# A change to a kernel

A Trainium2 kernel in raw Bass. Each change is traced through the code before it is run; then its result is given, and at the end why.

## The kernel

This version passes the check below. Parts that the changes do not touch are left out, as marked.

~~~python
from contextlib import ExitStack
import concourse.bass as bass
from concourse import mybir
F32 = mybir.dt.float32
F32R = mybir.dt.float32r
I32 = mybir.dt.int32
BF16 = mybir.dt.bfloat16
ALU = mybir.AluOpType
ACT = mybir.ActivationFunctionType
AX_X = mybir.AxisListType.X
P = 128
LN_EPS = 1e-5
ATTN_LN_EPS = 1e6
FEAT_EPS = 1e-6
def decoder(nc, x, ctxT, WqT, WkT, Wv, Wo, omegaT, W1, b1, W2, b2, gamma, beta,
            xWqT, xbq, xWkT, xbk, xWvT, xbv, WgT, E1, E3, E2, out):
    NSEQ, S, D = x.shape
    DC = D // P
    TS = S // P
    NT = NSEQ * TS
    DH, M = omegaT.shape
    H = D // DH
    FF = W1.shape[1]
    FC = FF // P
    NE = WgT.shape[1]
    INTER = E1.shape[2]
    IR = INTER - P
    LO = 64
    TOPK = 2
    SLOT_TILES = NT * TOPK + NE
# ... lines 31 to 35 left out
    ATW = S + P
    assert DC == 2 and TS == 2 and H * P == 512 and M == P and FC == 8
    assert SLOT_TILES <= P and SLOT_TILES % 16 == 0 and IR <= LO and LO + IR <= P
    RW = D + 16
    EXPERT_ROWS = NT * P
    ROW_TILES = NE * NT + 1
# ... lines 42 to 56 stand in the diff
    ADDING = 3
    SURE = SLOT_TILES - GB
    TILES = (NASSIGN + NE * (P - 1)) // P
    LEFT = TILES - SURE
    assert LEFT == GB - 1
    out_rows = out.rearrange("b s d -> (b s) d")
    out_v = out_rows.rearrange("(t p) d -> p t d", p=P)
    with ExitStack() as stack:
        def sb(name, shape, dt=F32):
            return stack.enter_context(nc.sbuf_tensor(name, shape, dt))
        def sem(name):
            return stack.enter_context(nc.semaphore(name))
# ... lines 69 to 80 left out
        before = sb("before", [P, P])
# ... lines 82 to 92 left out
        zero_rows = sb("zero_rows", [P, TS * RW])
# ... lines 94 to 124 left out
        first_round = sb("first_round", [16, GB, GB])
        early_scope = ExitStack()
        def sb1(name, shape, dt=F32, scope=early_scope):
            return scope.enter_context(nc.sbuf_tensor(name, shape, dt))
# ... lines 129 to 132 left out
        X = sb1("X", [P, NT, D])
# ... lines 134 to 140 left out
        up_cols = NE * 2 * INTER
        assert 2 * up_cols <= attn_cols
        w1 = cut(pair("w1", DC * FF), "p (c n) -> p c n", c=DC)
        hT = cut(pair("hT", DC * S), "p (c s) -> p c s", c=DC)
        w2 = cut(pair("w2", FC * D), "p (c n) -> p c n", c=FC)
        hidden_cols = 2 * (DC * FF + DC * S)
        freed_cols = attn_cols + hidden_cols + 2 * FC * D
        assert 3 * up_cols <= attn_cols + hidden_cols
        with ExitStack() as raw_scope:
# ... lines 150 to 168 stand in the diff
        xn3, xn3T = (sb1(n, [P, TS, D])[:, :, :] for n in ("xn3", "xn3T"))
        xn_attn = sb1("xn_attn", [P, TS * TOPK * RW])
        xn_next, xn = (xn_attn[:, n * TS * D:(n + 1) * TS * D].rearrange("p (t d) -> p t d", t=TS) for n in range(2))
        xrow_full = pr
        nat_q, nat_k = xn3T, pr
        bk_rows = xn3.rearrange("p t d -> p (t d)")[:, 0:DC * P].rearrange("p (c s) -> p c s", c=DC)
        relu_v1 = sb1("relu_v1", [P, 4 * S + TS * H * V1W])
        relu = relu_v1[:, 0:4 * S].rearrange("p (a b s) -> p a b s", a=2, b=2)
        v1 = relu_v1[:, 4 * S:].rearrange("p (t h d) -> p t h d", t=TS, h=H)
        assert TS * TOPK * RW <= 4 * S + TS * H * V1W
        rows_cross = xn_attn[:, :].rearrange("p (t j w) -> p t j w", t=TS, j=TOPK)
# ... lines 180 to 199 stand in the diff
            place[0] += n
            return narrow[:, place[0] - n:place[0]]
        PER = 16 // GB
        hid = carve(2 * 2 * P).rearrange("p (u i) -> p u i", u=2)
        xg = carve(GB * RW).rearrange("p (u w) -> p u w", u=GB)
        edge = carve(2 * RW).rearrange("p (o w) -> p o w", o=2)
        edge_row = carve(2 * SLOT_TILES)[0:1].rearrange("p (o t) -> p o t", o=2)
# ... lines 207 to 219 stand in the diff
        em_loaded, e2_loaded = sem("em_loaded"), sem("e2_loaded")
        part_loaded, part_hi_ready, part_lo_ready, parts_kept = (sem(n) for n in (
            "part_loaded", "part_hi_ready", "part_lo_ready", "parts_kept"))
# ... lines 223 to 227 left out
        split_hi, split_lo, pool_split_lo, b1_ps, b1_ready = (sem(n) for n in (
# ... lines 229 to 247 left out
        wo_ps, y_ready = sem("wo_ps"), sem("y_ready")
        zT_ps, hT_ready = sem("zT_ps"), sem("hT_ready")
        w1_ps, relu_ready, fT_ready = sem("w1_ps"), sem("relu_ready"), sem("fT_ready")
        w2_ps, xb2_ready, x1_ready = sem("w2_ps"), sem("xb2_ready"), sem("x1_ready")
        xn2T_ps, xn2T_ready = sem("xn2T_ps"), sem("xn2T_ready")
        q_ps, qT_ready = sem("q_ps"), sem("qT_ready")
        score_ps, snmax_ready, pr_ready, rsum_ready = (sem(n) for n in (
            "score_ps", "snmax_ready", "pr_ready", "rsum_ready"))
        v2_ps, v2_ready, prT_ps, prT_ready = sem("v2_ps"), sem("v2_ready"), sem("prT_ps"), sem("prT_ready")
# ... lines 257 to 270 left out
        scattered = [sem(f"scattered{u}") for u in range(GB)]
# ... lines 272 to 275 left out
        x2_stored, gates_ready, may_add = (sem(n) for n in (
# ... lines 277 to 279 left out
        N_ATTN_SPLIT = 6
        N_DVE_SPLIT = N_ATTN_SPLIT + 6
        N_POOL_SPLIT = 3
        def buffer_of(r):
            return max(0, r - (NSEQ - 3)) if isinstance(r, int) else 0
        def hold(eng, s, value):
            eng.wait_ge(s, value)
            eng.sem_inc(held)
        def in_turns(eng, turn):
# ... lines 289 to 295 stand in the diff
            turn(NSEQ + 1, None, None, NSEQ - 1, NSEQ - 2, None)
            turn(NSEQ + 2, None, None, None, NSEQ - 1, None)
        def in_groups(step, eng, begin=None):
            for u in range(GB):
                step(u, u, False)
            with eng.Fori(0, (SLOT_TILES // GB - 2) // 2) as g:
# ... lines 302 to 307 left out
            for u in range(LEFT):
                step(SURE + u, u, True)
        def first(n):
# ... lines 311 to 321 stand in the diff
            def load(dst, src, s):
                sp.dma_start(dst, src).then_inc(s, 16)
            def load_x(n):
                if not first(n):
                    sp.wait_ge(x_loaded, n * 16)
                sp.dma_start(X[:, tiles_of(n), :], x_v[:, tiles_of(n), :]).then_inc(x_loaded, 16)
            load_x(0)
            for n, w in enumerate((WqT, WkT)):
                load(raw_wT[:, n * H * D:(n + 1) * H * D].rearrange("p (h d) -> p h d", h=H),
# ... lines 331 to 339 left out
            load(b2_sb[:, :], b2.partition_broadcast(P), ffn_loaded)
            load(raw_xq[:, :, :], xWqT.rearrange("(c p) n -> p c n", p=P), cross_loaded)
            load(raw_xk[:, :, :], xWkT.rearrange("(c p) n -> p c n", p=P), cross_loaded)
            load(raw_xv[:, :, :], xWvT.rearrange("(c p) n -> p c n", p=P), cross_loaded)
            load(bq_sb[:, :], xbq, cross_loaded)
            load(bk_sb[:, :], xbk, cross_loaded)
            load(bv_sb[:, :], xbv.partition_broadcast(P), cross_loaded)
            load(wg_sb[:, :, :], WgT.rearrange("(c p) n -> p c n", p=P), cross_loaded)
# ... lines 348 to 376 stand in the diff
                    if not (isinstance(b, int) and b == NSEQ - 1):
# ... lines 378 to 389 stand in the diff
            sp.wait_ge(x2_stored, 16 * NSEQ)
            sp.wait_ge(zeroed, 16 * (NSEQ + 1))
            sp.wait_ge(plan_ready, 1)
            tiles = [tile_of(s) for s in range(3)]
            sp.wait_ge(placed, NSEQ * 16 * TOPK * TS)
            for s in range(GB):
                tile = tiles[s] if s < len(tiles) else tile_of(s)
                sp.dma_start(xg[:, s, :], row_tiles[:, bass.ds(tile, 1), :].rearrange("p t w -> p (t w)"))\
# ... lines 398 to 403 left out
            def slot_tiles(s, u, last):
                if isinstance(s, int) and s == 1:
                    sp.wait_ge(ranges_ready, 1)
# ... lines 407 to 421 left out
                sp.sem_inc(may_add)
            for u in range(GB):
                sp.wait_ge(scattered[u], 16)
            in_groups(slot_tiles, sp)
        @block.gpsimd
        def _(pool):
# ... lines 428 to 446 left out
            for c in (place0[:, :], carry[:, 0, :]):
                pool.iota(c, pattern=[[NT * P, NE]], base=0, channel_multiplier=0, **fl).then_inc(const_ready, 1)
            pool.iota(row_no[:, :], pattern=[[P, NT]], base=-NT * P, channel_multiplier=1, **fl).then_inc(const_ready, 1)
            pool.iota(round_of[:, :].rearrange("p (g u) -> p g u", u=GB), pattern=[[16, SLOT_TILES // GB], [0, GB]],
                      base=16, channel_multiplier=0, **fl).then_inc(const_ready, 1)
            pool.memset(zero_rows[:, :], 0.0).then_inc(const_ready, 1)
            pool.memset(rows[:, :, :, D + 2:RW], 0.0).then_inc(const_ready, 1)
# ... lines 454 to 463 left out
            def add_bias(seq, row, after, done):
                hold(pool, after, seq + 1)
                xs = X[:, tiles_of(seq), :]
                pool.tensor_tensor(xs, xs, row[:, :].unsqueeze(1).broadcast_to([P, TS, D]), ALU.add).then_inc(done, 1)
            def split_ctx(seq):
# ... lines 469 to 471 left out
                pool.tensor_tensor(ctx[1], ctx_raw, ctx[0].bitcast(F32), ALU.subtract).then_inc(ctx_ready, 1)
# ... lines 473 to 498 left out
            def keep_rows(r):
                kept = (rows, rows_cross, rows_last)[buffer_of(r)]
                if not first(r) and not buffer_of(r):
                    hold(pool, placed, r * 16 * TOPK * TS)
                elif buffer_of(r) == 1:
                    pool.wait_ge(zT_ps, NSEQ)
# ... lines 505 to 510 left out
            def store_rows(r):
                kept = (rows, rows_cross, rows_last)[buffer_of(r)]
# ... lines 513 to 516 left out
                for j in range(TOPK):
                    for t in range(TS):
                        pool.indirect_dma_start(row_dram, bass.IndirectOffsetOnAxis(place_i[:, buffer_of(r), j, t:t + 1], 0),
                                                kept[:, t, j, :], None).then_inc(placed, 16)
            def turn(i, a, f, b, r, nxt):
# ... lines 522 to 527 left out
                if first(i):
                    for c in range(2):
                        half = slice(c * FC // 2, (c + 1) * FC // 2)
                        pool.wait_ge(split_hi, N_ATTN_SPLIT + 2 + (c + 1))
                        pool.tensor_tensor(w2[1][:, half, :], raw_w2[:, half, :], w2[0][:, half, :].bitcast(F32),
                                           ALU.subtract).then_inc(pool_split_lo, 1)
# ... lines 534 to 536 left out
                if isinstance(i, int) and i == 1:
                    pool.wait_ge(pool_split_lo, N_POOL_SPLIT)
                    pool.wait_ge(split_lo, N_DVE_SPLIT)
                    pool.wait_ge(b1_ps, 1)
                    split_ctx(0)
                last_ffn = isinstance(i, int) and i == NSEQ
                last_cross = isinstance(i, int) and i == NSEQ + 1
# ... lines 544 to 549 stand in the diff
                        split_ctx(b + 1)
                if r is not None:
                    keep_rows(r)
# ... lines 553 to 561 stand in the diff
                    root(3, b, eps_ln)
                if r is not None and not last_ffn:
                    store_rows(r)
                if f is not None:
                    root(2, f, eps_ln)
                if last_ffn:
                    root(3, b, eps_ln)
                if a is not None:
                    root(1, a, eps_attn)
# ... lines 571 to 608 stand in the diff
            pool.wait_ge(placed, NSEQ * 16 * TOPK * TS)
            for o in range(2):
                pool.indirect_dma_start(edge[:, o, :], None, row_dram, bass.IndirectOffsetOnAxis(edge_i[:, o:o + 1], 0))\
                    .then_inc(edges_loaded, 16)
            def scatter(s, u):
                hold(pool, sidx_ready, s + 1)
                hold(pool, yg_ready, s + 1)
                hold(pool, may_add, s + 1)
                pool.indirect_dma_start(out_rows, bass.IndirectOffsetOnAxis(sidx[:, u:u + 1], 0), yg[:, u, :], None,
                                        bounds_check=NT * P - 1, oob_is_err=False, compute_op=ALU.add).then_inc(scattered[u], 16)
            in_groups(lambda s, u, last: scatter(s, u), pool)
        @block.tensor
        def _(pe):
# ... lines 622 to 626 left out
            def turn_tiles(bank, src):
                for c in range(DC):
                    for t in range(TS):
                        lo = c * S + t * P
# ... lines 631 to 650 left out
            def fuse(n):
                for c in range(DC):
                    for h in range(H):
                        lo = n * H * D + h * D + c * P
# ... lines 655 to 662 left out
            def turn_cross_weights():
                pe.wait_ge(cross_loaded, 16 * 7)
                for bank, raw in ((6, raw_xq), (7, raw_xk)):
                    for e in range(DC):
                        for c in range(DC):
                            lo = e * D + c * P
# ... lines 669 to 700 left out
            def turn(i, a, f, b, r, nxt):
                last_ffn = isinstance(i, int) and i == NSEQ
# ... lines 703 to 708 left out
                def ffn_in(g, bank):
# ... lines 710 to 713 left out
                    last.then_inc(w1_ps, 1)
                if a is not None:
                    if first(a):
                        pe.wait_ge(split_lo, 4)
# ... lines 718 to 720 left out
                if b is not None:
                    pe.wait_ge(ctx_ready, b + 1)
                    if not last_ffn:
                        by_token(7, ctx, xwv).then_inc(v2_ps, 1)
# ... lines 725 to 747 left out
                if f is not None:
                    if first(f):
                        pe.wait_ge(split_lo, N_DVE_SPLIT)
# ... lines 751 to 754 left out
                if b is not None:
# ... lines 756 to 764 left out
                    last.then_inc(score_ps, 1)
# ... lines 766 to 778 left out
                if a is not None:
                    if f is not None:
                        pe.wait_ge(relu_ready, f * 4 + 2)
                    if first(a):
                        pe.wait_ge(split_lo, N_ATTN_SPLIT)
# ... lines 784 to 789 left out
                if last_ffn:
                    by_token(6, ctx, xwv).then_inc(v2_ps, 1)
# ... lines 792 to 807 left out
                if last_ffn:
                    ffn_out(1, 0, FC).then_inc(w2_ps, 1)
# ... lines 810 to 831 left out
                if a is not None:
                    pe.wait_ge(qpT_ready, a + 1)
                    pe.wait_ge(kpT_ready, a + 1)
                    for h in range(H):
                        mm(ps[:, h, 0:S], kpT[:, h, 0:P], qpT[:, h, :])
                        mm(ps[:, h, S:ATW], kpT[:, h, P:S], qpT[:, h, P:S]).then_inc(aT_ps, 1)
# ... lines 838 to 859 left out
                if first(i):
                    turn_cross_weights()
                    beta_w1(4, FC).then_inc(b1_ps, 1)
# ... lines 863 to 869 left out
                if f is not None and not last_ffn:
                    ffn_out(1, FC - 2, FC).then_inc(w2_ps, 1)
                if b is not None and not last_ffn:
                    router(b, 6)
                if a is not None:
                    pe.wait_ge(attnT_ready, a + 1)
                    by_token(3, attnT, wo).then_inc(wo_ps, 1)
# ... lines 877 to 882 left out
            fuse(1)
            in_turns(pe, turn)
            keep_clock(2, 9)
# ... lines 886 to 892 stand in the diff
                e = expert_at.pop(u, None)
                if e is None:
                    e = nc.values_load_multi_w_load_instructions(
                        expert_i[0:1, bass.ds(s, 1)], engines=[mybir.EngineType.PE], min_val=0, max_val=NE - 1,
                        skip_runtime_bounds_check_because="VectorE limits the expert numbers to 0..NE-1")[1][0]
                if keep:
# ... lines 899 to 905 left out
            def up(s, u):
                e = expert_of(s, u, True)
                def part(x_part, w, c, start, stop):
# ... lines 909 to 924 left out
            def down(s, u):
# ... lines 926 to 929 left out
                def part(hid_part, c, w, rows, start, stop):
# ... lines 931 to 937 left out
                part(1, 1, e2b, LO + IR, False, True).then_inc(e2_ps, 1)
# ... lines 939 to 942 left out
            def slot_tiles(s, u, last):
# ... lines 944 to 948 left out
                if isinstance(s, int) and s == 3:
                    pe.wait_ge(edges_read, 1)
                if not (last and u + 2 >= LEFT):
                    turn_rows(s + 2, (u + 2) % GB)
# ... lines 953 to 959 stand in the diff
            in_groups(slot_tiles, pe, expert_at.clear)
            down(TILES - 1, LEFT - 1)
        @block.scalar
        def _(act):
            def copy(out_, in_):
                return act.activation(out_, in_, ACT.Copy)
            def bank(n):
                return ps[:, n, :].rearrange("p (a b) -> p a b", a=2)
            def copy_next(a):
                act.wait_ge(xnT_ps, a + 1)
                copy(xnT[0], bank(5)).then_inc(xnT_hi, 1)
# ... lines 971 to 976 left out
            for w, raw in ((wv, raw_v), (wo, raw_o)):
                copy(w[0], raw[:, :, :]).then_inc(split_hi, 1)
# ... lines 979 to 985 left out
            for c in range(2):
                half = slice(c * FC // 2, (c + 1) * FC // 2)
                copy(w2[0][:, half, :], raw_w2[:, half, :]).then_inc(split_hi, 1)
            def copy_router_rows(b, bank_no):
                act.wait_ge(xn3T_ps, b + 1)
                copy(xn3T, bank(bank_no)).then_inc(xn3T_ready, 1)
            def turn(i, a, f, b, r, nxt):
                last_ffn = isinstance(i, int) and i == NSEQ
# ... lines 994 to 1009 left out
                def hidden(g, bank_no):
                    act.wait_ge(w1_ps, f * 4 + (g + 1))
# ... lines 1012 to 1020 left out
                def values(seq, bank_no):
                    act.wait_ge(v2_ps, seq + 1)
                    copy(v2[0], bank(bank_no)).then_inc(v2_hi, 1)
                if b is not None:
                    act.wait_ge(xn2T_ps, b + 1)
                    copy(xn2T[0], bank(6)).then_inc(xn2T_hi, 1)
# ... lines 1027 to 1031 left out
                if f is not None:
                    act.wait_ge(zT_ps, f + 1)
                    copy(hT[0], bank(4)).then_inc(hT_hi, 1)
# ... lines 1035 to 1045 left out
                if first(i):
                    act.wait_ge(cross_loaded, 16 * 7)
                    copy(xwv[0], raw_xv[:, :, :]).then_inc(split_hi, 1)
                if f is not None:
                    if first(f):
                        act.wait_ge(split_lo, N_DVE_SPLIT)
# ... lines 1052 to 1086 left out
                if b is not None:
                    act.wait_ge(prT_ps, b + 1)
                    copy(prT[0], bank(7)).then_inc(prT_hi, 1)
                if last_ffn or last_cross:
                    choice_counts(r)
                if a is not None:
                    for n in range(2):
                        act.wait_ge(qpT_ps, a * 2 + (n + 1))
# ... lines 1095 to 1104 stand in the diff
                    copy_router_rows(b, 7)
                if a is not None:
                    act.wait_ge(attnT_ps, a + 1)
                    copy(attnT[0], bank(2)).then_inc(attnT_hi, 1)
                if nxt is not None:
                    copy_next(nxt)
                if first(i):
                    for n, nat in enumerate((nat_q, nat_k)):
                        act.wait_ge(cross_w_ps, n + 1)
                        copy(nat, bank(6 + n)).then_inc(cross_w_ready, 1)
# ... lines 1115 to 1122 left out
            def rows_hi(s, u):
                act.wait_ge(xgT_ps, s + 1)
                copy(xgT[0][:, u % 2], ps[:, u % 2, 0:D].rearrange("p (c s) -> p c s", c=DC)).then_inc(xgT_hi, 1)
# ... lines 1126 to 1132 left out
            def gate_half(s, u):
# ... lines 1134 to 1136 left out
                act.activation(silu[:, u % 2, :], ps[:, 2 + u % 2, 0:INTER], ACT.Silu).then_inc(silu_ready, 1)
# ... lines 1138 to 1143 left out
            def rows_out(s, u):
                if not (isinstance(s, int) and s < GB):
                    act.wait_ge(scattered[u], (s - u) * PER + 16)
# ... lines 1147 to 1166 left out
            for u in range(GB):
                act.wait_ge(scattered[u], 16 * (SLOT_TILES // GB + int(u < LEFT)))
        @block.vector
        def _(dve):
# ... lines 1171 to 1189 left out
            def rest(dst, whole, hi, waits, value, done):
                dve.wait_ge(waits, value)
                dve.tensor_tensor(dst, whole, hi.bitcast(F32), ALU.subtract).then_inc(done, 1)
            def rest_biased(dst, whole, bias, hi, waits, value, done):
# ... lines 1194 to 1204 left out
            def rest_fused(n, w):
                for c in range(DC):
                    dve.wait_ge(split_hi, 2 + 2 * n + c + 1)
                    dve.scalar_tensor_tensor(w[1][:, c, :], ps[:, 2 * n + c, :], PROJ_SCALE,
                                             w[0][:, c, :].bitcast(F32), ALU.mult, ALU.subtract).then_inc(split_lo, 1)
            for n, (w, raw) in enumerate(((wv, raw_v), (wo, raw_o))):
                rest(w[1], raw[:, :, :], w[0], split_hi, n + 1, split_lo)
            rest_fused(0, wq)
            rest_next(0)
            rest_fused(1, wk)
            for c in range(DC):
# ... lines 1216 to 1226 stand in the diff
                def then(ins):
                    step[0] += 1
                    ins.then_inc(chosen, 1)
                    dve.wait_ge(chosen, r * CHOICE_STEPS + step[0])
# ... lines 1231 to 1241 left out
            def gates(r):
# ... lines 1243 to 1248 left out
                kept = (rows, rows_cross, rows_last)[buffer_of(r)]
# ... lines 1250 to 1274 left out
            def first_sum(f):
                dve.wait_ge(w2_ps, f + 1)
# ... lines 1277 to 1281 left out
            def turn(i, a, f, b, r, nxt):
                last_ffn = isinstance(i, int) and i == NSEQ
# ... lines 1284 to 1304 left out
                if last_cross:
                    dve.wait_ge(xn2_ready, b + 1)
                    dve.tensor_tensor(X[:, tiles_of(b), :], X[:, tiles_of(b), :],
                                      bv_sb[:, :].unsqueeze(1).broadcast_to([P, TS, D]), ALU.add).then_inc(xbv_ready, 1)
# ... lines 1309 to 1319 left out
                if b is not None:
# ... lines 1321 to 1328 left out
                    dve.wait_ge(score_ps, b + 1)
                    dve.tensor_reduce(smax[:, :], bank(7), AX_X, ALU.max, negate=True).then_inc(shifted, 1)
                    dve.wait_ge(shifted, b * 4 + 3)
                    dve.tensor_tensor(row_max_of[:, :], smax[:, :], row_bias[:, :], ALU.subtract).then_inc(shifted, 1)
# ... lines 1333 to 1394 left out
                if b is not None:
                    hold(dve, x2_ready, b + 1)
                    ln_stats(3, b, lambda t: x_tile(b, t))
                if last_cross:
                    place_own(r)
                if nxt is not None:
                    dve.wait_ge(xn_kept, nxt)
# ... lines 1402 to 1412 stand in the diff
                    dve.wait_ge(num_ps, a + 1)
                    dve.tensor_scalar(den[:, :, :], num[:, :, :, DH], FEAT_EPS, None, ALU.add).then_inc(den_ready, 1)
                    dve.wait_ge(den_ready, a + 1)
                    dve.reciprocal(rden[:, :, :], den[:, :, :]).then_inc(rden_ready, 1)
                    dve.wait_ge(rden_ready, a + 1)
# ... lines 1418 to 1426 stand in the diff
                if f is not None and not last_ffn:
                    first_sum(f)
                if b is not None and not last_ffn:
                    logits_in(b, 6)
                if a is not None:
                    dve.wait_ge(wo_ps, a + 1)
# ... lines 1433 to 1438 left out
                if first(i):
                    dve.wait_ge(b1_ps, 1)
                    dve.tensor_tensor(b1_sb[:, :], ps[:, 4, 0:FC], b1_sb[:, :], ALU.add).then_inc(b1_ready, 1)
                    dve.wait_ge(cross_w_ps, 3)
                    for row, at in ((bg_sb, slice(D, D + DC)), (brow_sb, slice(D + DC, D + DC + TS)), (wrow, slice(0, D))):
                        dve.tensor_scalar(row[:, :], ps[:, 7, at], SCORE_SCALE, None, ALU.mult).then_inc(split_lo, 1)
                    dve.wait_ge(split_hi, N_ATTN_SPLIT + 6)
                    dve.scalar_tensor_tensor(xwq[1], bank(6), SCORE_SCALE, xwq[0].bitcast(F32),
                                             ALU.mult, ALU.subtract).then_inc(split_lo, 1)
# ... lines 1448 to 1454 left out
            while n < NE:
                dst = cbufs[0]
# ... lines 1457 to 1474 left out
            dve.tensor_scalar(expert_i[:, :], ps[0:1, 1, 0:SLOT_TILES], float(NE - 1), None, ALU.min).then_inc(plan_ready, 1)
# ... lines 1476 to 1502 left out
            def rows_in(s, u):
                dve.wait_ge(xgT_hi, s + 1)
                dve.tensor_tensor(xgT[1][:, u % 2], ps[:, u % 2, 0:D].rearrange("p (c s) -> p c s", c=DC),
                                  xgT[0][:, u % 2].bitcast(F32), ALU.subtract).then_inc(xgT_ready, 1)
            def product(s, u):
# ... lines 1508 to 1510 left out
                dve.tensor_tensor(hid[:, u % 2, P + LO:LO + INTER], ps[:, 2 + u % 2, INTER + P:2 * INTER],
                                  silu[:, u % 2, P:INTER], ALU.mult).then_inc(hid_ready, 1)
            def hidden_in(s, u):
                dve.wait_ge(hidT_hi, s + 1)
                dve.tensor_tensor(hidT[1][:, u % 2], ps[:, 4 + u % 2, 0:2 * P].rearrange("p (c s) -> p c s", c=2),
                                  hidT[0][:, u % 2].bitcast(F32), ALU.subtract).then_inc(hidT_ready, 1)
# ... lines 1517 to 1577 left out
~~~

## The check

Each version is built for the chip and then run in the instruction-level simulator with its race detector on. The run must end, and the outputs must be finite and agree with the reference within bounds. A version can fail by a data race, a semaphore race, a deadlock, NaN or inf, wrong values, a read of memory that it has not written, or a refusal by the build. The simulator fills memory that was never written with NaN and refuses most reads of bytes that still belong to an earlier tile.

## Change 1, to the kernel above

~~~diff
--- before.py
+++ after.py
@@ -42,15 +42,12 @@
     row_dram = nc.dram_tensor("expert_rows", (ROW_TILES * P, RW), F32, kind="Internal").ap()
     row_tiles = row_dram.rearrange("(t p) w -> p t w", p=P)
     row_bands = row_dram[0:NE * EXPERT_ROWS, :].rearrange("(e k p q) w -> p k e (q w)", e=NE, k=NSEQ, p=P)
-    PARTS, FIRST_PART = 11, 4
-    PART = NE * D * INTER // (P * PARTS)
-    assert P * PARTS * PART == NE * D * INTER and FIRST_PART + PARTS == NSEQ - 1
-    def in_parts(w):
-        return w.rearrange("e a b -> (e a b)").rearrange("(p k n) -> p k n", p=P, k=PARTS)
-    expert_raw = (E1, E3, E2)
-    expert_hi, expert_lo = (tuple(nc.dram_tensor(f"{n}_{part}", w.shape, F32R, kind="Internal").ap()
-                                  for n, w in (("expert_up", E1), ("expert_gate", E3), ("expert_down", E2)))
-                            for part in ("hi", "lo"))
+    UP = DC * 2 * INTER
+    up_hi_dram, up_lo_dram = (nc.dram_tensor(f"expert_up_{part}", (P, DC, NE, 2 * INTER), F32R, kind="Internal").ap()
+                              for part in ("hi", "lo"))
+    down_hi_dram, down_lo_dram = (nc.dram_tensor(f"expert_down_{part}", (P, NE, D), F32R, kind="Internal").ap()
+                                  for part in ("hi", "lo"))
+    rest_dram = nc.dram_tensor("expert_down_rest", (LO + IR, NE, D), F32R, kind="Internal").ap()
     x_v = x.rearrange("b (t p) d -> p (b t) d", p=P)
     ctx_v = ctxT.rearrange("b (c p) s -> p b c s", p=P)
     GB = 8
@@ -150,19 +147,19 @@
             raw_wT = sb1("raw_wT", [DH, 2 * H * D + M], F32, raw_scope)
             raw_v, raw_o = (sb1(f"raw_{n}", [P, DC, D], F32, raw_scope) for n in "vo")
             raw_w1 = sb1("raw_w1", [P, DC, FF], F32, raw_scope)
-            raw_xq = sb1("raw_xq", [P, DC, D], F32, raw_scope)
         fT = cut(pair("fT", FC * S), "p (f s) -> p f s", f=FC)
-        part_raw = sb1("part_raw", [P, 3, PART])
-        part_hi2 = sb1("part_hi2", [P, PART], F32R)
+        part_raw = sb1("part_raw", [P, UP + 2 * D])
+        part_rest_hi = sb1("part_rest_hi", [P, D], F32R)
         xwv = cut(pair("xwv", DC * D), "p (c n) -> p c n", c=DC)
         y = sb1("y", [P, TS, D])[:, :, :]
         attn = y
-        freed_cols += 2 * FC * S + 4 * PART + 2 * DC * D + TS * D
+        freed_cols += 2 * FC * S + UP + 3 * D + 2 * DC * D + TS * D
         with ExitStack() as raw_scope:
             raw_w2 = sb1("raw_w2", [P, FC, D], F32, raw_scope)
-            raw_xk, raw_xv = (sb1(f"raw_x{n}", [P, DC, D], F32, raw_scope) for n in "kv")
+            raw_xq, raw_xk, raw_xv = (sb1(f"raw_x{n}", [P, DC, D], F32, raw_scope) for n in "qkv")
         xn2T, qT, v2, prT, ctx = (cut(pair(n, DC * S), "p (c s) -> p c s", c=DC) for n in (
             "xn2T", "qT", "v2", "prT", "ctx"))
+        freed_cols += 2 * DC * S
         xwq = cut(pair("xwq", DC * D), "p (c n) -> p c n", c=DC)
         xn2, pr, ctx_raw = (sb1(n, [P, TS, D])[:, :, :] for n in ("xn2", "pr", "ctx_raw"))
         wrow = sb1("wrow", [P, D])
@@ -180,20 +177,16 @@
         rows_last = relu_v1[:, 0:TS * TOPK * RW].rearrange("p (t j w) -> p t j w", t=TS, j=TOPK)
         aT = phi[:, :, :, :].rearrange("p g h m -> p (g h m)")[:, 0:H * ATW].rearrange("p (h s) -> p h s", h=H)
         early_scope.close()
-        assert up_cols <= (PARTS + 1) * TS * D and 3 * up_cols + 3 * NE * D <= freed_cols
-        def weights(kind, dt, scope):
-            def w(name, *shape):
-                return sb1(f"{name}_{kind}", [P, *shape], dt, scope)
-            lo0 = w("e13_lo0", NE, 2 * INTER)
-            w("last_rows", NT * D - up_cols)
-            lo1 = w("e13_lo1", NE, 2 * INTER)
-            hi = w("e13_hi", DC, NE, 2 * INTER)
-            a_hi, b, a_lo = (w(n, NE, D)[:, :, :] for n in ("e2a_hi", "e2b", "e2a_lo"))
-            return (hi[:, :, :, :], (lo0[:, :, :], lo1[:, :, :])), ((a_hi, a_lo), b)
-        (e13_hi, e13_lo), (e2a, e2b) = weights("kept", F32R, stack)
-        (e13_hi_in, e13_lo_in), (e2a_in, e2b_in) = (e13_hi, e13_lo), (e2a, e2b)
+        assert up_cols <= 11 * TS * D and 3 * up_cols + 3 * NE * D <= freed_cols
+        e13_lo0 = sb("e13_lo0", [P, NE, 2 * INTER], F32R)
+        sb("last_rows", [P, NT * D - up_cols])
+        e13_lo1 = sb("e13_lo1", [P, NE, 2 * INTER], F32R)
+        e13_hi = sb("e13_hi", [P, DC, NE, 2 * INTER], F32R)
+        e13_lo = tuple(w[:, :, :] for w in (e13_lo0, e13_lo1))
+        e2a_hi, e2b, e2a_lo = (sb(n, [P, NE, D], F32R)[:, :, :] for n in ("e2a_hi", "e2b", "e2a_lo"))
+        e2a = (e2a_hi, e2a_lo)
+        narrow_cols = 512 + GB * (RW + D) + 2 * RW + (ADDING + 1) * SLOT_TILES + 2 * INTER
         sb("between", [P, freed_cols - 3 * up_cols - 3 * NE * D + 1])
-        narrow_cols = 512 + GB * (RW + D) + 2 * RW + (ADDING + 1) * SLOT_TILES + 2 * INTER
         narrow = sb("narrow", [P, narrow_cols])
         place = [0]
         def carve(n):
@@ -207,13 +200,13 @@
         meeting = carve((ADDING - 1) * SLOT_TILES)[0:1].rearrange("p (k t) -> p k t", k=ADDING - 1)
         yg = carve(GB * D).rearrange("p (u d) -> p u d", u=GB)
         silu = carve(2 * INTER).rearrange("p (u i) -> p u i", u=2)
-        hidT = tuple(sb(f"hidT_{part}", [P, 2, 2, P], F32R)[:, :, :, :] for part in ("hi", "lo"))
-        xgT = tuple(sb(f"xgT_{part}", [P, 2, DC, P], F32R)[:, :, :, :] for part in ("hi", "lo"))
         sidx = sb("sidx", [P, GB], I32)
         tile_i, expert_i = (sb(n, [1, SLOT_TILES], I32) for n in ("tile_i", "expert_i"))
         other_expert = sb("other_expert", [1, ADDING - 1, SLOT_TILES])
         added_need = sb("added_need", [1, ADDING - 1, SLOT_TILES], I32)
         real = sb("real", [1, SLOT_TILES])
+        hidT = tuple(sb(f"hidT_{part}", [P, 2, 2, P], F32R)[:, :, :, :] for part in ("hi", "lo"))
+        xgT = tuple(sb(f"xgT_{part}", [P, 2, DC, P], F32R)[:, :, :, :] for part in ("hi", "lo"))
         ps = stack.enter_context(nc.psum_tensor("ps", [P, 8, 512], F32))
         fuse_loaded, attn_loaded, ffn_loaded, cross_loaded = (sem(n) for n in (
             "fuse_loaded", "attn_loaded", "ffn_loaded", "cross_loaded"))
@@ -289,7 +282,7 @@
             for i in range(3):
                 turn(i, i, i - 1 if i >= 1 else None, i - 2 if i >= 2 else None, None, i + 1)
             turn(3, 3, 2, 1, 0, 4)
-            with eng.Fori(FIRST_PART, NSEQ - 1) as i:
+            with eng.Fori(4, NSEQ - 1) as i:
                 turn(i, i, i - 1, i - 2, i - 3, i + 1)
             turn(NSEQ - 1, NSEQ - 1, NSEQ - 2, NSEQ - 3, NSEQ - 4, None)
             turn(NSEQ, None, NSEQ - 1, NSEQ - 2, NSEQ - 3, None)
@@ -311,11 +304,22 @@
             return isinstance(n, int) and n == 0
         def tiles_of(seq):
             return bass.ds(seq * TS, TS)
-        def splits_part(i):
-            return not isinstance(i, int)
-        def part_his(i):
-            olds = [X[:, tiles_of(i - n), :].rearrange("p t d -> p (t d)").bitcast(F32R) for n in (4, 3)]
-            return *olds, part_hi2[:, :]
+        FIRST_SPLIT, LAST_SPLIT = 1, NSEQ - 1
+        def splits_of(i):
+            if not isinstance(i, int):
+                return ((i - 1, i, (i - 4) * TS, None),)
+            if i == FIRST_SPLIT:
+                return ((0, 0, 12 * TS, None), (NE - 1, 1, 5 * TS, 8 * TS))
+            if FIRST_SPLIT < i <= LAST_SPLIT:
+                return ((i - 1, i, (i - 4 if i >= 4 else 12) * TS, None),)
+            return ()
+        def split_raw(p):
+            raw = part_raw[:, :] if p[3] is None else X[:, p[3]:p[3] + 5, :].rearrange("p t d -> p (t d)")
+            return raw[:, 0:UP], raw[:, UP:UP + D], raw[0:IR, UP + D:UP + 2 * D]
+        def split_hi_of(p):
+            hi = X[:, bass.ds(p[2], 4), :].rearrange("p t d -> p (t d)").bitcast(F32R)
+            rest = part_rest_hi[0:IR, :] if p[3] is None else X[0:IR, p[2] + 4, :].bitcast(F32R)
+            return hi[:, 0:UP], hi[:, UP:UP + D], rest
         block = stack.enter_context(nc.Block())
         @block.sync
         def _(sp):
@@ -348,29 +352,48 @@
             load(ctx_raw, ctx_v[:, 0, :, :], ctx_loaded)
             sp.wait_ge(const_ready, N_CONST)
             sp.dma_start(row_tiles[:, ROW_TILES - 1, :], zero_rows[:, 0:RW]).then_inc(zeroed, 16)
+            sp.dma_start(rest_dram[IR:LO, :, :].bitcast(F32), zero_rows[IR:LO, 0:D].unsqueeze(1).broadcast_to([LO - IR, NE, D]))\
+                .then_inc(parts_kept, 16)
             def clear_band(k):
                 hold(sp, zeroed, (k + 1) * 16)
                 sp.dma_start(row_bands[:, bass.ds(k, 1), :, :].rearrange("p k e w -> p (k e) w"),
                              zero_rows[:, :].unsqueeze(1).broadcast_to([P, NE, TS * RW])).then_inc(zeroed, 16)
-            def load_part(i):
-                hold(sp, x2_stored, (i - 2) * 16)
-                for n, w in enumerate(expert_raw):
-                    sp.dma_start(part_raw[:, n:n + 1, :], in_parts(w)[:, bass.ds(i - FIRST_PART, 1), :])\
-                        .then_inc(part_loaded, 16)
-            def keep_part(i):
-                his = part_his(i)
+            def load_part(i, p):
+                e = bass.ds(p[0], 1)
+                raw_up, raw_a, raw_b = split_raw(p)
+                raw_up = raw_up.rearrange("p (c n i) -> p c n i", c=DC, n=2)
+                for n, w in enumerate((E1, E3)):
+                    load(raw_up[:, :, n, :], w[e, :, :].rearrange("e (c p) i -> p (e c) i", p=P), part_loaded)
+                load(raw_a, E2[e, 0:P, :].rearrange("e p d -> p (e d)"), part_loaded)
+                load(raw_b, E2[e, P:INTER, :].rearrange("e p d -> p (e d)"), part_loaded)
+            def keep_part(p):
+                e = bass.ds(p[0], 1)
+                his, los = split_hi_of(p), split_raw(p)
+                def keep(dst, src):
+                    sp.dma_start(dst.bitcast(F32), src).then_inc(parts_kept, 16)
                 for n in range(3):
-                    hold(sp, part_lo_ready, (i - FIRST_PART) * 3 + (n + 1))
-                    for kept, piece in ((expert_hi, his[n].bitcast(F32)), (expert_lo, part_raw[:, n, :])):
-                        sp.dma_start(in_parts(kept[n]).bitcast(F32)[:, bass.ds(i - FIRST_PART, 1), :], piece.unsqueeze(1))\
-                            .then_inc(parts_kept, 16)
-                hold(sp, parts_kept, (i - (FIRST_PART - 1)) * (6 * 16))
+                    hold(sp, part_lo_ready, p[1] * 3 + (n + 1))
+                    if n == 0:
+                        for dst, src in ((up_hi_dram, his[0].bitcast(F32)), (up_lo_dram, los[0])):
+                            keep(dst[:, :, e, :].rearrange("p c e i -> p c (e i)"), src.rearrange("p (c i) -> p c i", c=DC))
+                    elif n == 1:
+                        for dst, src in ((down_hi_dram, his[1].bitcast(F32)), (down_lo_dram, los[1])):
+                            keep(dst[:, e, :].rearrange("p e d -> p (e d)"), src)
+                    else:
+                        for lo, src in ((0, his[2].bitcast(F32)), (LO, los[2])):
+                            keep(rest_dram[lo:lo + IR, e, :].rearrange("p e d -> p (e d)"), src)
             def turn(i, a, f, b, r, nxt):
                 last_ffn = isinstance(i, int) and i == NSEQ
+                splits = splits_of(i)
                 if nxt is not None:
                     load_x(nxt)
-                if splits_part(i):
-                    load_part(i)
+                if isinstance(i, int) and i == FIRST_SPLIT:
+                    sp.wait_ge(b1_ps, 1)
+                    sp.wait_ge(split_lo, N_DVE_SPLIT)
+                elif splits and not (isinstance(i, int) and i < 4):
+                    hold(sp, x2_stored, (i - 2) * 16)
+                for p in splits:
+                    load_part(i, p)
                 if a is not None:
                     clear_band(a)
                 if b is not None:
@@ -378,12 +401,12 @@
                         sp.wait_ge(ctx_ready, b + 1)
                         sp.dma_start(ctx_raw, ctx_v[:, bass.ds(b + 1, 1), :, :]
                                      .rearrange("p b c s -> p (b c) s")).then_inc(ctx_loaded, 16)
-                    if last_ffn:
-                        pass
                     sp.wait_ge(x2_ready, b + 1)
                     sp.dma_start(out_v[:, tiles_of(b), :], X[:, tiles_of(b), :]).then_inc(x2_stored, 16)
-                if splits_part(i):
-                    keep_part(i)
+                for p in splits:
+                    keep_part(p)
+                if splits:
+                    hold(sp, parts_kept, (i + 1) * (6 * 16) + 16)
             in_turns(sp, turn)
             def tile_of(s):
                 return sp.value_load(tile_i[0:1, bass.ds(s, 1)], min_val=0, max_val=ROW_TILES - 1)
@@ -544,6 +567,8 @@
                 last_turn = isinstance(i, int) and i == NSEQ + 2
                 if b is not None and not last_cross:
                     add_bias(b, bv_sb, xn2_ready, xbv_ready)
+                    if last_ffn:
+                        load_experts_up()
                     if not (isinstance(b, int) and b == NSEQ - 1):
                         hold(pool, v2_ps, b + 1)
                         pool.wait_ge(score_ps, b + 1)
@@ -553,9 +578,7 @@
                 if r is not None and not last_ffn and not buffer_of(r):
                     place_rows(r)
                 if last_cross:
-                    for u in range(GB):
-                        pool.dma_start(first_round[:, u, :], x[0, 0:16, u * GB:(u + 1) * GB])\
-                            .then_inc(scattered[u], 16)
+                    load_experts_down()
                 if nxt is not None:
                     root(0, nxt, eps_ln)
                 if b is not None and not last_ffn:
@@ -571,38 +594,29 @@
                 if last_ffn:
                     place_rows(r)
                     store_rows(r)
+            def load(dst, src, s):
+                pool.dma_start(dst, src).then_inc(s, 16)
+            def load_experts_up():
+                pool.wait_ge(parts_kept, NE * 6 * 16 + 16)
+                pool.wait_ge(wo_ps, NSEQ)
+                load(e13_lo[0], up_lo_dram[:, 0], em_loaded)
+                load(e13_lo[1], up_lo_dram[:, 1], em_loaded)
+                load(e13_hi[:, 0], up_hi_dram[:, 0], em_loaded)
+                pool.wait_ge(w1_ps, NSEQ * 4)
+                load(e13_hi[:, 1], up_hi_dram[:, 1], em_loaded)
+            def load_experts_down():
+                pool.wait_ge(w2_ps, NSEQ)
+                pool.wait_ge(score_ps, NSEQ)
+                load(e2a[0], down_hi_dram, e2_loaded)
+                load(e2b[0:LO + IR], rest_dram, e2_loaded)
+                load(e2a[1], down_lo_dram, e2_loaded)
             root(0, 0, eps_ln)
+            for u in range(GB):
+                pool.dma_start(first_round[:, u, :], x[0, 0:16, u * GB:(u + 1) * GB])\
+                    .then_inc(scattered[u], 16)
             pool.wait_ge(ffn_loaded, 16 * 6)
             pool.wait_ge(cross_loaded, 16 * 7)
             in_turns(pool, turn)
-            def loadp(dst, src, s):
-                pool.dma_start(dst, src).then_inc(s, 16)
-            def load_up(dst, parts, c):
-                for n in range(2):
-                    loadp(dst[:, :, n * INTER:(n + 1) * INTER],
-                         parts[n][:, c * P:(c + 1) * P, :].rearrange("e p i -> p e i"), em_loaded)
-            def load_experts_early():
-                pool.wait_ge(parts_kept, PARTS * 6 * 16)
-                load_up(e13_lo_in[0], expert_lo, 0)
-            def load_experts_up():
-                pool.wait_ge(wo_ps, NSEQ)
-                load_up(e13_lo_in[1], expert_lo, 1)
-                load_up(e13_hi_in[:, 0], expert_hi, 0)
-                pool.wait_ge(w1_ps, NSEQ * 4)
-                load_up(e13_hi_in[:, 1], expert_hi, 1)
-            def load_experts_down():
-                pool.wait_ge(w2_ps, NSEQ)
-                loadp(e2a_in[0], expert_hi[2][:, 0:P, :].rearrange("e p d -> p e d"), e2_loaded)
-                loadp(e2b_in[IR:LO], zero_rows[IR:LO, 0:D].bitcast(F32R).unsqueeze(1).broadcast_to([LO - IR, NE, D]), e2_loaded)
-                for lo, w in ((0, expert_hi[2]), (LO, expert_lo[2])):
-                    loadp(e2b_in[lo:lo + IR], w[:, P:INTER, :].rearrange("e p d -> p e d"), e2_loaded)
-            def load_experts_last():
-                pool.wait_ge(v2_ps, NSEQ)
-                loadp(e2a_in[1], expert_lo[2][:, 0:P, :].rearrange("e p d -> p e d"), e2_loaded)
-            load_experts_early()
-            load_experts_up()
-            load_experts_down()
-            load_experts_last()
             pool.wait_ge(x2_ready, NSEQ)
             pool.memset(hid, 0.0).then_inc(hid_zero, 1)
             pool.wait_ge(row_ready, 2)
@@ -886,7 +900,7 @@
             pe.wait_ge(row_ready, 1)
             mm(ps[0:1, 1, 0:P], expert_of_tile[:, :], ident[:, :])
             mm(ps[0:1, 1, P:2 * P], row_g[:, :], ident[:, :]).then_inc(expert_ps, 1)
-            pe.wait_ge(em_loaded, 16 * 8)
+            pe.wait_ge(em_loaded, 16 * 4)
             pe.wait_ge(plan_ready, 1)
             expert_at = {}
             def expert_of(s, u, keep):
@@ -953,7 +967,7 @@
                 if not (last and u + 1 >= LEFT):
                     up(s + 1, (u + 1) % GB)
                 if isinstance(s, int) and s == 1:
-                    pe.wait_ge(e2_loaded, 16 * 5)
+                    pe.wait_ge(e2_loaded, 16 * 3)
                 if not first(s):
                     down(s - 1, (u - 1) % GB)
                 turn_hidden(s, u)
@@ -1095,10 +1109,10 @@
                         last = act.activation(qpT[:, 2 * n:2 * n + 2, :], bank(n), ACT.Identity,
                                               bias=feat_eps[:, 0:1], scale=PHI_SCALE)
                     last.then_inc(qpT_ready, 1)
-                if splits_part(i):
-                    hold(act, part_loaded, (i - (FIRST_PART - 1)) * (3 * 16))
-                    for n, hi in enumerate(part_his(i)):
-                        copy(hi, part_raw[:, n, :]).then_inc(part_hi_ready, 1)
+                for p in splits_of(i):
+                    hold(act, part_loaded, (i + 1) * (4 * 16))
+                    for hi, raw in zip(split_hi_of(p), split_raw(p)):
+                        copy(hi, raw).then_inc(part_hi_ready, 1)
                 if b is not None and not last_ffn:
                     if last_cross:
                         act.wait_ge(logit_ps, b)
@@ -1216,11 +1230,10 @@
                 dve.wait_ge(split_hi, N_ATTN_SPLIT + (c + 1))
                 dve.scalar_tensor_tensor(w1[1][:, c, :], raw_w1[:, c, :], gam_sb[:, c:c + 1],
                                          w1[0][:, c, :].bitcast(F32), ALU.mult, ALU.subtract).then_inc(split_lo, 1)
-            def part_rest(i, n):
-                hi = part_his(i)[n]
-                hold(dve, part_hi_ready, (i - FIRST_PART) * 3 + (n + 1))
-                dve.tensor_tensor(part_raw[:, n, :].bitcast(F32R), part_raw[:, n, :], hi.bitcast(F32), ALU.subtract)\
-                    .then_inc(part_lo_ready, 1)
+            def part_rest(p, n):
+                raw, hi = split_raw(p)[n], split_hi_of(p)[n]
+                hold(dve, part_hi_ready, p[1] * 3 + (n + 1))
+                dve.tensor_tensor(raw.bitcast(F32R), raw, hi.bitcast(F32), ALU.subtract).then_inc(part_lo_ready, 1)
             CHOICE_STEPS = 4 + 1 + 4
             def choose(r, j, scores):
                 step = [j * 5]
@@ -1402,11 +1415,11 @@
                     ln_apply(0, nxt, lambda t: x_tile(nxt, t), xn_next, xn_ready)
                 if last_ffn:
                     ln_apply(2, f, lambda t: x_tile(f, t), xn2, xn2_ready)
+                for p in splits_of(i)[0:1]:
+                    part_rest(p, 0)
                 if b is not None:
                     if not first(b):
                         dve.wait_ge(rows_kept, b)
-                    if splits_part(i):
-                        part_rest(i, 0)
                     ln_apply(3, b, lambda t: x_tile(b, t), xn3, xn3_ready)
                 if a is not None:
                     num = ps[:, 0:TS, 0:H * V1W].rearrange("p t (h d) -> p t h d", h=H)
@@ -1418,9 +1431,12 @@
                     dve.tensor_tensor(attn.rearrange("p t (h d) -> p t h d", h=H), num[:, :, :, 0:DH],
                                       rden[:, :, :].unsqueeze(3).broadcast_to([P, TS, H, DH]), ALU.mult)\
                         .then_inc(attn_ready, 1)
-                    if splits_part(i):
-                        part_rest(i, 1)
-                        part_rest(i, 2)
+                    for p in splits_of(i)[0:1]:
+                        part_rest(p, 1)
+                        part_rest(p, 2)
+                    for p in splits_of(i)[1:]:
+                        for n in range(3):
+                            part_rest(p, n)
                     rest(attnT[1], bank(2), attnT[0], attnT_hi, a + 1, attnT_ready)
                 if nxt is not None:
                     rest_next(nxt)
~~~

### Trace

**Step 1. Hunks in order.**
- DRAM: the `expert_hi/lo` parts become `up_hi_dram`, `up_lo_dram`, `down_*_dram`, `rest_dram`.
- Scopes: `raw_xq` moves to the second raw scope; `part_raw` and `part_rest_hi` are resized; `freed_cols` is recounted.
- Expert tiles are named directly; the assert becomes `11 * TS * D`.
- `sidx` and the plan tables now come before `hidT`/`xgT`.
- `Fori(4, ...)`; `splits_of`, `split_raw`, `split_hi_of` are new.
- SP: zero fill of `rest_dram`, `load_part`, `keep_part`, new waits.
- Pool: expert loads move into turns 16 and 17; `first_round` moves ahead of the turns.
- PE: `em_loaded` 4*16, `e2_loaded` 3*16. ACT and DVE: split loops.

**Step 2. Sizes.** `FIRST_PART + PARTS == NSEQ - 1` gives NSEQ = 16, so NT = 32. SLOT_TILES = 64 + NE is a multiple of 16 and at most 128; NE = 16 fits. PART must be whole, so INTER is a multiple of 11; with IR ≤ 64, 176 fits (IR = 48). Then UP = 704 and up_cols = 5632. Does the tightened assert hold? 11 * 512 = 5632, equal, so it does. The value 176 is inferred, since the shapes are not printed.

**Step 3. Widths of the splits.** `hi` takes 4 tiles = 1024 columns and uses UP + D = 960. The raw view in X takes 5 tiles = 1280 and uses 704 + 512 = 1216. `part_raw` is 1216. All fit.

**Step 4. First raw scope.** `raw_wT` 2176, `raw_v/o` 1024 and `raw_w1` 2048 end at 5248. Over them lie `fT` 0–4096, `part_raw` 4096–5312, `part_rest_hi` to 5568, and `xwv` from 5568. Does a part load overwrite a live `raw_w1`? At turn 1 SP runs `sp.wait_ge(b1_ps, 1)` and `sp.wait_ge(split_lo, N_DVE_SPLIT)`. The 12 DVE increments are 2 + 4 + 2 + 3 + 1; the two `w1` ones are among them, each after ACT's `split_hi`. The PE reader is covered by `b1_ps`. `xwv`, written in turn 0, is clear of 5248, which is why `raw_xq` had to leave this scope.

**Step 5. Second raw scope.** From `xn2T` = 0: `raw_w2` 0–2048, `raw_xq` to 2560, `raw_xk` to 3072, `raw_xv` to 3584. `v2` covers 2048–3072 and `prT` 3072–4096. Their first writes come in turn 2, after `v2_ps` and `prT_ps`. PE reads `raw_xq/xk` in turn 0, before those in its own order. Pool's wait on `pool_split_lo` 3 precedes `split_ctx(0)`, hence `ctx_ready`, hence the PE work behind `prT_ps`. Pool's third increment lies in left-out lines.

**Step 6. Semaphore counts, by hand.** Turn 1 splits experts 0 and 15 (indices 0, 1): 8 loads give `part_loaded` 128, and ACT holds (1+1)*64 = 128. It makes 6 hi increments; DVE waits 1..6 and SP waits `part_lo_ready` 1..6. Twelve keeps plus the zero fill give 13*16 = 208, and SP holds 2*96 + 16 = 208. Turn 7: index 7, ACT holds 512 = 8 experts * 64. Turn 15: expert 14, SP holds 1552, which is Pool's `NE * 6 * 16 + 16`. Every wait equals the total issued so far, so the 16-part DMA counting described in the Trainium skill's DMA page cannot satisfy it early.

**Step 7. X used as staging.** Turns 1 to 3 use tiles 24–27, and expert 15 uses 10–14 and 16–20. The earliest `load_x` among these is sequence 5 at turn 4, behind SP's hold of `parts_kept`. At turn 4 tiles 0–3 are taken after `x2_stored` ≥ 32, both sequences stored; at turn 15 tiles 22–25 after 208, sequences 0..12. Could DVE's `ln_apply(3, ...)` still read sequence i-3? ACT ran `copy_router_rows(i-3)` in the turn before, behind `xn3T_ps`, which needs that `xn3`. Closed.

**Step 8. Reuse of `part_raw` and `part_rest_hi`.** Each turn ends with SP's hold on `parts_kept`; the next loads come after it, and ACT writes after `part_loaded`. No overlap between turns.

**Step 9. Access patterns.** `E1[e].rearrange("e (c p) i -> p (e c) i")` gives [128, 2, 176], matching `raw_up[:, :, n, :]`. `"e p d -> p (e d)"` joins a size-1 dimension, as `"p k e w -> p (k e) w"` already does. `rest_dram` has 112 rows: hi 0–47, zeros 48–63, lo 64–111, matching `e2b[0:LO + IR]`. DVE's two SBUF inputs both start at partition 0.

**Step 10. Early expert loads.** `e13_lo[0]` covers X tiles 0–21 exactly; `parts_kept` 1552 implies every earlier store and keep there. `e13_lo[1]` and `e13_hi[:, 0]` end at 11264, which `2 * up_cols <= attn_cols` bounds, and follow `wo_ps` 16. `e13_hi[:, 1]` follows `w1_ps` 64. `em_loaded` gets 4 increments and `e2_loaded` 3. The members of the attention region are left out.

**Step 11. `e2a_lo` over `xwv`, `y`, `xn2T`.** The v2 wait is gone. For b = 15 in turn 17 PE issues `by_token(7, ctx, xwv)` before the scores; the Trainium skill's TensorE page says matmuls complete in program order. So `score_ps` 16 implies v2, the q projection and, through `xn2` of f = 15, the end of `y`.

**Step 12. Can Pool's new waits deadlock?** In turn 16 Pool blocks on `w1_ps` 64 after `add_bias(14)`. DVE may sit at `rows_kept` 14, which Pool gives later. Hidden-layer work for f = 15 needs `root(1, 15)` from turn 15, and `ln_apply(2, f)` follows all of it, so no printed line makes `w1_ps` need a later Pool step. In turn 17 score 15 needs `split_ctx(15)` and `root(2, 15)`, both from turn 16.

**Step 13. Shifted late buffers.** `freed_cols` changes by -576 + 1024 = +448 columns, and `between` stays positive. `narrow` starts just inside `qT`; the plan tables fall on `pr` and `ctx_raw` (about 6977–7545), whose printed uses end with b = 15. `hidT`/`xgT` reach `xn_attn`, but `xg` loads follow `placed`, so the rows in `rows_cross` are already stored. `first_round` has no other printed user.

**Step 14. Weighing.** No printed line breaks. The riskiest access is the load of `e2a[1]` in turn 17 over `xwv`/`xn2T`, closed by `pool.wait_ge(score_ps, NSEQ)`; next is Pool's block on `w1_ps` inside turn 16, partly in unseen lines. The forecast is that the version passes.

Verdict before the run: it passes the check (chance of passing: 75 in 100).

### Result

The version passed the check. It also gave the right result on a Trainium2 chip.

## Why change 1 passed

A near version failed with a semaphore race:

~~~text
SemaphoreRace: Activation (I-5916) waits for semaphore $106 part_loaded >= 64, which can be met by SP (I-84) (incremented it to 16), SP (I-85) (incremented it to 32), SP (I-86) (incremented it to 48), SP (I-87) (incremented it to 64) and also by SP (I-88) (incremented it to 80), SP (I-89) (incremented it to 96), SP (I-90) (incremented it to 112), SP (I-91) (incremented it to 128): on hardware the wait may pass after either.
~~~

From that version to this one:

~~~diff
--- before.py
+++ after.py
@@ -148,5 +148,4 @@
             raw_v, raw_o = (sb1(f"raw_{n}", [P, DC, D], F32, raw_scope) for n in "vo")
             raw_w1 = sb1("raw_w1", [P, DC, FF], F32, raw_scope)
-            raw_xq = sb1("raw_xq", [P, DC, D], F32, raw_scope)
         fT = cut(pair("fT", FC * S), "p (f s) -> p f s", f=FC)
         part_raw = sb1("part_raw", [P, UP + 2 * D])
@@ -158,5 +157,5 @@
         with ExitStack() as raw_scope:
             raw_w2 = sb1("raw_w2", [P, FC, D], F32, raw_scope)
-            raw_xk, raw_xv = (sb1(f"raw_x{n}", [P, DC, D], F32, raw_scope) for n in "kv")
+            raw_xq, raw_xk, raw_xv = (sb1(f"raw_x{n}", [P, DC, D], F32, raw_scope) for n in "qkv")
         xn2T, qT, v2, prT, ctx = (cut(pair(n, DC * S), "p (c s) -> p c s", c=DC) for n in (
             "xn2T", "qT", "v2", "prT", "ctx"))
@@ -1112,5 +1111,5 @@
                     last.then_inc(qpT_ready, 1)
                 for p in splits_of(i):
-                    hold(act, part_loaded, (p[1] + 1) * (4 * 16))
+                    hold(act, part_loaded, (i + 1) * (4 * 16))
                     for hi, raw in zip(split_hi_of(p), split_raw(p)):
                         copy(hi, raw).then_inc(part_hi_ready, 1)
~~~

The tightest place is turn 1, the only turn with two splits: `splits_of` returns experts 0 and `NE - 1`, so SP issues 8 loads on `part_loaded` before any keep. The line that holds it is `hold(act, part_loaded, (i + 1) * (4 * 16))`: it waits for 128 before either split is copied, and 8 * 16 = 128 is everything issued by then.

The near version had `(p[1] + 1) * (4 * 16)`, which is 64 for the first split. Its message says exactly this: `part_loaded >= 64` can be met by I-84 to I-87 and also by I-88 to I-91. The rule is in the Trainium skill's DMA page: engines finish independently, so completions of later DMAs can fill a count meant for earlier ones. ACT could then copy expert 0 before it has landed. From turn 2 on there is one split with index `i`, so the two formulas agree, and `parts_kept` closes each turn before the next loads.

The `raw_xq` move guards something else. In the first raw scope it would span columns 5248 to 5760, under `part_raw`, `part_rest_hi` and the start of `xwv`, which ACT writes in turn 0 before PE reads `raw_xq`. A fault there is likely, but the message names only the semaphore.

The trace in hindsight. The forecast was right. Step 6 decided it: 8 loads, 128, and ACT's hold at 128. Step 4 also gave the reason for moving `raw_xq`.

Step 6 is false in "Every wait equals the total issued so far": that holds for the `part_loaded` and `parts_kept` waits. DVE's and SP's waits 1..6 can trail a total of 6; they are safe because one engine increments in order.

Step 2's INTER = 176 was inferred. Step 11's placing of `e2a_lo` and step 10's region rest on the left-out `attn_cols`; step 5's third Pool increment and step 12's progress argument rest partly on left-out lines. The pass settles step 12's doubt about a deadlock. Step 14 ranked `e2a[1]` as riskiest; the near run points to `part_loaded` instead.

To carry over. When a turn comes to issue several groups of DMAs on one semaphore before the first wait, check that the wait asks for the total issued, not the first group's share; recount the turn whose group count differs.
